# Fused adaLN block in direct Bass: Mamba scan of one 512-token chunk overlapped with the 65-expert MoE of the previous chunk, synchronised by hand

A Trainium2 kernel in raw Bass, reviewed for correctness before it was run.

## The reference

~~~python
import numpy as np
import jax
import jax.numpy as jnp
def _softmax(x, axis=-1):
    return jax.nn.softmax(x, axis=axis)
def _gelu(x):
    return jax.nn.gelu(x, approximate=True)
def _silu(x):
    return jax.nn.silu(x)
def _sigmoid(x):
    return jax.nn.sigmoid(x)
def _layernorm(x, axis=-1, eps=1e-05):
    m = jnp.mean(x, axis=axis, keepdims=True)
    v = jnp.var(x, axis=axis, keepdims=True)
    return (x - m) / jnp.sqrt(v + eps)
def _scatter_add(tgt, idx, src, axis=0):
    return tgt.at[idx].add(src)
def _segment_sum(src, seg, n):
    return jax.ops.segment_sum(src, seg, n)
kernel_name = 'mk_adaln_d1_jaxref_r8_3c0ce7'
def setup_inputs(seed: int=0):
    np.random.seed(seed)
    _w = jnp.asarray
    def _L0_attn_setup():
        import jax, jax.numpy as jnp
        import numpy as np
        BATCH, SEQ = (2, 256)
        HID = 256
        INTER = 512
        STATE = 16
        RANK = 128
        K = 4
        key = jax.random.key(seed)
        ks = jax.random.split(key, 8)
        s = 0.02
        return {'hidden_states': jax.random.normal(ks[0], (BATCH, SEQ, HID), jnp.float32), 'in_proj_w': jax.random.normal(ks[1], (2 * INTER, HID), jnp.float32) * s, 'conv_w': jax.random.normal(ks[2], (INTER, 1, K), jnp.float32) * s, 'conv_b': jnp.zeros((INTER,), jnp.float32), 'x_proj_w': jax.random.normal(ks[3], (RANK + 2 * STATE, INTER), jnp.float32) * s, 'dt_proj_w': jax.random.normal(ks[4], (INTER, RANK), jnp.float32) * s, 'dt_proj_b': jax.random.normal(ks[5], (INTER,), jnp.float32) * s, 'A_log': jnp.log(jnp.broadcast_to(jnp.arange(1, STATE + 1, dtype=jnp.float32), (INTER, STATE))), 'D': jnp.ones((INTER,), jnp.float32), 'out_proj_w': jax.random.normal(ks[6], (HID, INTER), jnp.float32) * s}
    _L0_attn_in = _L0_attn_setup()
    def _L0_ffn_setup():
        import jax, jax.numpy as jnp
        import numpy as np
        H = 256
        E = 64
        I = 64
        SI = 64
        TOP_K = 8
        B, T = (2, 64)
        key = jax.random.key(seed)
        ks = jax.random.split(key, 8)
        s = 0.02
        return {'h': jax.random.normal(ks[0], (B, T, H), jnp.float32), 'gate_w': jax.random.normal(ks[1], (E, H), jnp.float32) * s, 'gu_w': jax.random.normal(ks[2], (E, 2 * I, H), jnp.float32) * s, 'dp_w': jax.random.normal(ks[3], (E, H, I), jnp.float32) * s, 'sh_gate_w': jax.random.normal(ks[4], (SI, H), jnp.float32) * s, 'sh_up_w': jax.random.normal(ks[5], (SI, H), jnp.float32) * s, 'sh_down_w': jax.random.normal(ks[6], (H, SI), jnp.float32) * s, 'sh_gate1_w': jax.random.normal(ks[7], (1, H), jnp.float32) * s}
    _L0_ffn_in = _L0_ffn_setup()
    _L0_c = _w((lambda *s: np.random.randn(*s).astype(np.float32) * 0.05)(1, 256))
    _L0_wmod = _w((lambda *s: np.random.randn(*s).astype(np.float32) * 0.05)(256, 6 * 256) * 256 ** (-0.5))
    _d = {'L0_attn_hidden_states': _L0_attn_in['hidden_states'], 'L0_attn_in_proj_w': _L0_attn_in['in_proj_w'], 'L0_attn_conv_w': _L0_attn_in['conv_w'], 'L0_attn_conv_b': _L0_attn_in['conv_b'], 'L0_attn_x_proj_w': _L0_attn_in['x_proj_w'], 'L0_attn_dt_proj_w': _L0_attn_in['dt_proj_w'], 'L0_attn_dt_proj_b': _L0_attn_in['dt_proj_b'], 'L0_attn_A_log': _L0_attn_in['A_log'], 'L0_attn_D': _L0_attn_in['D'], 'L0_attn_out_proj_w': _L0_attn_in['out_proj_w'], 'L0_ffn_gate_w': _L0_ffn_in['gate_w'], 'L0_ffn_gu_w': _L0_ffn_in['gu_w'], 'L0_ffn_dp_w': _L0_ffn_in['dp_w'], 'L0_ffn_sh_gate_w': _L0_ffn_in['sh_gate_w'], 'L0_ffn_sh_up_w': _L0_ffn_in['sh_up_w'], 'L0_ffn_sh_down_w': _L0_ffn_in['sh_down_w'], 'L0_ffn_sh_gate1_w': _L0_ffn_in['sh_gate1_w'], 'L0_c': _L0_c, 'L0_wmod': _L0_wmod}
    _x0 = _d['L0_attn_hidden_states']
    _d['L0_attn_hidden_states'] = jax.random.normal(jax.random.fold_in(jax.random.key(seed), 1), (1, 2048, 256), dtype=_x0.dtype)
    del _x0
    return _d
def reference(L0_attn_hidden_states, L0_attn_in_proj_w, L0_attn_conv_w, L0_attn_conv_b, L0_attn_x_proj_w, L0_attn_dt_proj_w, L0_attn_dt_proj_b, L0_attn_A_log, L0_attn_D, L0_attn_out_proj_w, L0_ffn_gate_w, L0_ffn_gu_w, L0_ffn_dp_w, L0_ffn_sh_gate_w, L0_ffn_sh_up_w, L0_ffn_sh_down_w, L0_ffn_sh_gate1_w, L0_c, L0_wmod):
    def _L0_attn_ref(hidden_states, in_proj_w, conv_w, conv_b, x_proj_w, dt_proj_w, dt_proj_b, A_log, D, out_proj_w):
        import jax, jax.numpy as jnp
        import numpy as np
        BATCH, SEQ = (2, 256)
        HID = 256
        INTER = 512
        STATE = 16
        RANK = 128
        K = 4
        B, L, _ = hidden_states.shape
        proj = jnp.einsum('blh,ph->blp', hidden_states, in_proj_w)
        u, gate = jnp.split(proj, 2, axis=-1)
        uc = jnp.swapaxes(u, 1, 2)
        conv = jax.lax.conv_general_dilated(uc, conv_w, window_strides=(1,), padding=[(K - 1, 0)], dimension_numbers=('NCH', 'OIH', 'NCH'), feature_group_count=INTER)
        u = jax.nn.silu(conv + conv_b[None, :, None])
        ssm_p = jnp.einsum('bdl,pd->blp', u, x_proj_w).astype(jnp.float32)
        dt_r, Bm, Cm = jnp.split(ssm_p, [RANK, RANK + STATE], axis=-1)
        dt = jax.nn.softplus(jnp.einsum('blr,dr->bld', dt_r, dt_proj_w) + dt_proj_b)
        A = -jnp.exp(A_log)
        def step(state, xs):
            dt_t, B_t, C_t, u_t = xs
            dA = jnp.exp(dt_t[:, :, None] * A[None])
            state = dA * state + (dt_t * u_t)[:, :, None] * B_t[:, None, :]
            y = jnp.einsum('bdn,bn->bd', state, C_t)
            return (state, y)
        xs = (jnp.swapaxes(dt, 0, 1), jnp.swapaxes(Bm, 0, 1), jnp.swapaxes(Cm, 0, 1), jnp.moveaxis(u, 2, 0))
        init = jnp.zeros((B, INTER, STATE), jnp.float32)
        _, ys = jax.lax.scan(step, init, xs)
        y = jnp.moveaxis(ys, 0, 1) + jnp.swapaxes(u, 1, 2) * D[None, None, :]
        y = y * jax.nn.silu(gate)
        return jnp.einsum('bld,hd->blh', y, out_proj_w)
    def _L0_ffn_ref(h, gate_w, gu_w, dp_w, sh_gate_w, sh_up_w, sh_down_w, sh_gate1_w):
        import jax, jax.numpy as jnp
        import numpy as np
        H = 256
        E = 64
        I = 64
        SI = 64
        TOP_K = 8
        B, T = (2, 64)
        Bb, Tt, Hh = h.shape
        x = h.reshape(Bb * Tt, Hh)
        N = x.shape[0]
        logits = x @ gate_w.T
        topv, topi = jax.lax.top_k(logits, TOP_K)
        rw = jax.nn.softmax(topv.astype(jnp.float32), axis=-1).astype(x.dtype)
        W = jnp.zeros((N, E), x.dtype).at[jnp.arange(N)[:, None], topi].set(rw)
        gu = jnp.einsum('nh,eih->nei', x, gu_w)
        gate, up = (gu[..., :I], gu[..., I:])
        inter = jax.nn.silu(gate) * up
        inter_w = inter * W[:, :, None]
        out = jnp.einsum('nei,ehi->nh', inter_w, dp_w)
        sh_inter = jax.nn.silu(x @ sh_gate_w.T) * (x @ sh_up_w.T)
        sh_out = sh_inter @ sh_down_w.T
        sh_g = jax.nn.sigmoid(x @ sh_gate1_w.T)
        out = out + sh_g * sh_out
        return out.reshape(Bb, Tt, Hh)
    x = L0_attn_hidden_states
    mod = (_silu(L0_c) @ L0_wmod).reshape(L0_c.shape[0], 6, 1, -1)
    sa, ca, ga, sb, cb, gb = (mod[:, 0], mod[:, 1], mod[:, 2], mod[:, 3], mod[:, 4], mod[:, 5])
    ga = (2 * (ga >= 0) - 1) * jnp.maximum(jnp.abs(ga), 0.25)
    gb = (2 * (gb >= 0) - 1) * jnp.maximum(jnp.abs(gb), 0.25)
    h = _layernorm(x, axis=-1) * (1 + ca) + sa
    x = x + ga * _L0_attn_ref(h, L0_attn_in_proj_w, L0_attn_conv_w, L0_attn_conv_b, L0_attn_x_proj_w, L0_attn_dt_proj_w, L0_attn_dt_proj_b, L0_attn_A_log, L0_attn_D, L0_attn_out_proj_w)
    h = _layernorm(x, axis=-1) * (1 + cb) + sb
    x = x + gb * _L0_ffn_ref(h, L0_ffn_gate_w, L0_ffn_gu_w, L0_ffn_dp_w, L0_ffn_sh_gate_w, L0_ffn_sh_up_w, L0_ffn_sh_down_w, L0_ffn_sh_gate1_w)
    return x
_drawn_inputs = setup_inputs
def setup_inputs(seed=0):
    import zlib
    import numpy as np
    out = dict(_drawn_inputs(seed))
    spreads = {'L0_attn_conv_b': (0.0, 0.8), 'L0_attn_D': (1.0, 0.6)}
    factors = {'L0_attn_in_proj_w': 8.0,
     'L0_attn_conv_w': 8.0,
     'L0_attn_x_proj_w': 8.0,
     'L0_attn_dt_proj_w': 8.0,
     'L0_attn_dt_proj_b': 8.0,
     'L0_attn_A_log': 8.0,
     'L0_attn_out_proj_w': 8.0,
     'L0_ffn_gate_w': 64.0,
     'L0_ffn_gu_w': 64.0,
     'L0_ffn_dp_w': 64.0,
     'L0_ffn_sh_gate_w': 64.0,
     'L0_ffn_sh_up_w': 64.0,
     'L0_ffn_sh_down_w': 64.0,
     'L0_ffn_sh_gate1_w': 64.0,
     'L0_c': 8.0,
     'L0_wmod': 8.0}
    for name, (base, spread) in spreads.items():
        noise = np.random.default_rng([zlib.crc32(name.encode()), seed]).standard_normal(out[name].shape)
        drawn = base * np.exp(spread * noise) if base else spread * noise
        out[name] = jnp.asarray(drawn.astype(out[name].dtype))
    for name, factor in factors.items():
        out[name] = (out[name] * factor).astype(out[name].dtype)
    return out
~~~

## The kernel

A first version; none has passed the check yet.

The kernel computes the adaLN-modulated Mamba layer and the routed MoE layer in one launch. The sequence is cut into four chunks of 512 tokens, and a software pipeline runs the scan of chunk p on ScalarE, VectorE and GpSimd while TensorE runs the expert pairs of chunk p-1. Expert weights stream through four SBUF slots, the shared expert rides along as a 65th expert, and the eight PSUM banks are shared between projections, decays, gate/up products and the MoE accumulator. All ordering is by explicit semaphores whose targets are computed from the loop registers.

~~~python
from contextlib import ExitStack
import concourse.bass as bass
from concourse import mybir
P = 128
def adaln_mamba_moe(nc, x_in, in_proj, conv_w, conv_b, x_proj, dt_proj, dt_b, a_log, d_skip,
                    out_proj, router, pair_w, cond, wmod, out):
    fp32 = mybir.dt.float32
    bf16 = mybir.dt.bfloat16
    u32 = mybir.dt.uint32
    ALU = mybir.AluOpType
    ACT = mybir.ActivationFunctionType
    AX = mybir.AxisListType
    L, H = x_in.shape
    KH = H // P
    DB = conv_b.shape[1]
    TAPS = conv_w.shape[2]
    N = a_log.shape[2]
    R = dt_proj.shape[0]
    E = router.shape[2] - 1
    PAIRS = pair_w.shape[0]
    T = 512
    CH = L // T
    TT = T // P
    EPS = 1e-5
    BODY = 8
    UNITS = DB * N
    SLOTS = 4
    HALVES = 2
    LOADS = [(PAIRS + SLOTS - 1 - s) // SLOTS for s in range(SLOTS)]
    QUSES = [(PAIRS + 1) // 2, PAIRS // 2]
    GU = KH * 2 * P
    assert N == HALVES * BODY and PAIRS == SLOTS * BODY + 1 and DB == 4 and KH == 2 and R == P
    TINY = 2.0 ** -7
    CAP = 40.0
    ctx = ExitStack()
    with ctx:
        def sb(name, shape, dt=fp32):
            return ctx.enter_context(nc.sbuf_tensor(name, shape, dt))
        def sem(name):
            return ctx.enter_context(nc.semaphore(name))
        w_in = sb("w_in", [P, KH, 2 * DB * P])
        w_conv = sb("w_conv", [P, DB, TAPS])
        b_conv = sb("b_conv", [P, DB])
        w_xp = sb("w_xp", [P, DB, R + 2 * N])
        w_dt = sb("w_dt", [R, DB * P])
        b_dt = sb("b_dt", [P, DB])
        a_neg = sb("a_neg", [P, DB, N])
        d_sk = sb("d_sk", [P, DB])
        w_out = sb("w_out", [P, DB, H])
        w_rt = sb("w_rt", [P, KH, E + 1])
        ident = sb("ident", [P, P])
        zeros_bf = sb("zeros_bf", [P, T], bf16)
        c_col = sb("c_col", [P, KH])
        c_th = sb("c_th", [P, KH])
        c_rep = sb("c_rep", [P, KH, P])
        ones = sb("ones", [P, P])
        mod_col = sb("mod_col", [P, 6 * KH])
        ga_row = sb("ga_row", [P, 2, H])
        ga_tmp = sb("ga_tmp", [P, 2, H])
        gb_col = sb("gb_col", [P, KH])
        gb_tmp = sb("gb_tmp", [P, KH])
        x_tok = sb("x_tok", [P, TT, H])
        x_norm = sb("x_norm", [P, TT, H])
        x_mid = sb("x_mid", [P, TT, H])
        y_out = sb("y_out", [P, TT, H])
        stats = sb("stats", [P, TT, 6])
        mean_var = sb("mean_var", [P, TT, 2])
        rstd = sb("rstd", [P, TT])
        var_eps = sb("var_eps", [P, TT])
        newton = sb("newton", [P, TT])
        h_attn = sb("h_attn", [P, KH, T])
        h_moe = sb("h_moe", [P, KH, T])
        u_raw = sb("u_raw", [P, DB, TAPS - 1 + T])
        u = sb("u", [P, DB, T])
        z_gate = sb("z_gate", [P, DB, T])
        dt = sb("dt", [P, DB, T])
        dtu = sb("dtu", [P, DB, T])
        y = sb("y", [P, DB, T])
        dt_low = sb("dt_low", [R, T])
        bc_low = sb("bc_low", [2 * N, T])
        tmp_c = sb("tmp_c", [P, DB, T])
        b_rep = sb("b_rep", [P, HALVES, T])
        c_repl = sb("c_repl", [P, HALVES, T])
        d_bu = sb("d_bu", [P, 2, T])
        states = sb("states", [P, HALVES, DB, T])
        prod = sb("prod", [P, 2, T])
        carry = sb("carry", [P, DB, N])
        tmp_a = states[:, 0, :, :]
        tmp_b = states[:, 1, :, :]
        pw = sb("pw", [P, SLOTS, GU + H])
        w_rep = sb("w_rep", [P, SLOTS, T])
        th = sb("th", [P, 2, T])
        act1 = sb("act1", [P, 2, T])
        act2 = sb("act2", [P, 2, T])
        inter = sb("inter", [P, 2, T])
        o_fm = sb("o_fm", [P, KH, T])
        logits = sb("logits", [P, TT, E + 1])
        top8 = sb("top8", [P, TT, 8])
        knocked = sb("knocked", [P, TT, E])
        chosen = sb("chosen", [P, TT, E])
        neg_max = sb("neg_max", [P, TT])
        e_val = sb("e_val", [P, TT, E])
        sh_th = sb("sh_th", [P, TT, 1])
        e_sum = sb("e_sum", [P, TT])
        e_rec = sb("e_rec", [P, TT])
        w_tok = sb("w_tok", [P, TT, E + 2])
        w_fm = sb("w_fm", [E + 2, T])
        bc_dram = nc.dram_tensor("bc_scratch", (2 * N, T), fp32, kind="Internal").ap()
        w_dram = nc.dram_tensor("w_scratch", (E + 2, T), fp32, kind="Internal").ap()
        bank = [ctx.enter_context(nc.psum_tensor(f"bank{i}", [P, T], fp32)) for i in range(8)]
        gate_ps, up_ps, out_ps, da_ps = bank[0:2], bank[2:4], bank[4:6], bank[6:8]
        four = [bank[2], bank[3], bank[6], bank[7]]
        weights_in = sem("weights_in")
        ident_ready = sem("ident_ready")
        dve_setup = sem("dve_setup")
        silu_c_th = sem("silu_c_th")
        silu_c_rep = sem("silu_c_rep")
        mod_ready = sem("mod_ready")
        a_ready = sem("a_ready")
        waits_passed = sem("waits_passed")
        x_arrived = sem("x_arrived")
        x_free = sem("x_free")
        dve_pre = sem("dve_pre")
        dve_post = sem("dve_post")
        var1_ready, var2_ready = sem("var1_ready"), sem("var2_ready")
        ln_ready = sem("ln_ready")
        root1_ready, root2_ready = sem("root1_ready"), sem("root2_ready")
        xn_ready = sem("xn_ready")
        xnT_ready = sem("xnT_ready")
        xn2_ready = sem("xn2_ready")
        xn2T_ready = sem("xn2T_ready")
        ofm_ready = sem("ofm_ready")
        dve_setup_steps = sem("dve_setup_steps")
        h_ready = sem("h_ready")
        inproj_ready = sem("inproj_ready")
        u_evacuated = sem("u_evacuated")
        z_th_ready = sem("z_th_ready")
        hist_saved = sem("hist_saved")
        conv_ready = sem("conv_ready")
        u_th_ready = sem("u_th_ready")
        u_ready = sem("u_ready")
        z_done = sem("z_done")
        xproj_ready = sem("xproj_ready")
        dt_low_ready = sem("dt_low_ready")
        bc_ready = sem("bc_ready")
        bc_written = sem("bc_written")
        dtp_ready = sem("dtp_ready")
        capped = sem("capped")
        e_ready = sem("e_ready")
        log_ready = sem("log_ready")
        scan_in_ready = sem("scan_in_ready")
        b_arrived = [sem(f"b_arrived{i}") for i in range(HALVES)]
        c_arrived = [sem(f"c_arrived{i}") for i in range(HALVES)]
        dbu_done = [sem(f"dbu_done{i}") for i in range(HALVES)]
        da_ready = sem("da_ready")
        scan_done = [sem(f"scan_done{i}") for i in range(2)]
        prod_done = [sem(f"prod_done{i}") for i in range(HALVES)]
        acc_done = sem("acc_done")
        carry_saved = [sem(f"carry_saved{i}") for i in range(HALVES)]
        w_arrived = [sem(f"w_arrived{i}") for i in range(SLOTS)]
        wrep_arrived = [sem(f"wrep_arrived{i}") for i in range(SLOTS)]
        pair_done = [sem(f"pair_done{i}") for i in range(SLOTS)]
        gate_ready = sem("gate_ready")
        up_ready = sem("up_ready")
        th_ready = sem("th_ready")
        act1_ready = sem("act1_ready")
        gu_used = [sem(f"gu_used{i}") for i in range(2)]
        inter_ready = sem("inter_ready")
        moe_ready = sem("moe_ready")
        o_ready = sem("o_ready")
        oT_ready = sem("oT_ready")
        yout_ready = sem("yout_ready")
        stored = sem("stored")
        gated = sem("gated")
        attn_ready = sem("attn_ready")
        logits_ready = sem("logits_ready")
        negmax_ready = sem("negmax_ready")
        e_val_ready = sem("e_val_ready")
        wtok_ready = sem("wtok_ready")
        wT_ready = sem("wT_ready")
        w_fm_ready = sem("w_fm_ready")
        w_written = sem("w_written")
        block = ctx.enter_context(nc.Block())
        def wait_alone(eng, signal, value):
            eng.wait_ge(signal, value)
            eng.sem_inc(waits_passed, 1)
        SA, CA, GA, SB, CB, GB = range(6)
        def col(j, k):
            return mod_col[:, j * KH + k:j * KH + k + 1]
        def wmod_sb(k):
            return (dt, dtu)[k][:].rearrange("p d t -> p (d t)")[:, 0:6 * H]
        @block.sync
        def _(sp):
            small = [(w_in, in_proj), (w_conv, conv_w), (b_conv, conv_b), (w_xp, x_proj),
                     (w_dt, dt_proj), (b_dt, dt_b), (a_neg, a_log), (d_sk, d_skip),
                     (w_out, out_proj), (w_rt, router), (c_col, cond)]
            for k in range(KH):
                sp.dma_start(wmod_sb(k), wmod[:, k, :]).then_inc(weights_in, 16)
            for dst, src in small:
                sp.dma_start(dst[:], src).then_inc(weights_in, 16)
            def load_x(p):
                sp.wait_ge(x_free, p)
                sp.dma_start(x_tok[:], x_in[bass.ts(p, T), :].rearrange("(t p) h -> p t h", p=P)) \
                    .then_inc(x_arrived, 16)
            def write_bc(p):
                for hf in range(HALVES):
                    wait_alone(sp, b_arrived[hf], 16 * BODY * p)
                    wait_alone(sp, c_arrived[hf], 16 * BODY * p)
                sp.wait_ge(bc_ready, p + 1)
                sp.dma_start(bc_dram, bc_low[:]).then_inc(bc_written, 16)
                wait_alone(sp, bc_written, 16 * (p + 1))
            def load_state(p, i, hf):
                g = p * BODY + i
                n = i * HALVES + hf
                wait_alone(sp, dbu_done[hf], g * DB)
                sp.dma_start(b_rep[:, hf, :], bc_dram[bass.ds(n, 1), :].to_broadcast([P, T])) \
                    .then_inc(b_arrived[hf], 16)
                wait_alone(sp, prod_done[hf], g * DB)
                sp.dma_start(c_repl[:, hf, :], bc_dram[bass.ds(n + N, 1), :].to_broadcast([P, T])) \
                    .then_inc(c_arrived[hf], 16)
            def load_pair(m, j, s, before):
                wait_alone(sp, pair_done[s], m * LOADS[s] + before)
                sp.dma_start(pw[:, s, :], pair_w[bass.ds(j, 1), :, :].rearrange("a p n -> (a p) n")) \
                    .then_inc(w_arrived[s], 16)
                for e in range(2):
                    sp.dma_start(w_rep[64 * e:64 * e + 64, s, :],
                                 w_dram[bass.ds(j * 2 + e, 1), :].to_broadcast([64, T])) \
                        .then_inc(wrep_arrived[s], 16)
            def phase(p, scan, moe):
                m = p - 1
                if scan:
                    load_x(p)
                if moe:
                    sp.wait_ge(w_written, 16 * p)
                    load_pair(m, 0, 0, 0)
                if scan:
                    write_bc(p)
                with sp.Fori(0, BODY) as i:
                    for hf in range(HALVES):
                        if scan:
                            load_state(p, i, hf)
                        if moe:
                            for s in (2 * hf, 2 * hf + 1):
                                t = (s + 1) % SLOTS
                                load_pair(m, i * SLOTS + s + 1, t, i + (1 if t == 0 else 0))
                if moe:
                    for k in range(TT // 2):
                        wait_alone(sp, yout_ready, m * (TT // 2) + k + 1)
                    sp.dma_start(out[bass.ts(m, T), :].rearrange("(t p) h -> p t h", p=P), y_out[:]) \
                        .then_inc(stored, 16)
                if scan:
                    for s in range(SLOTS):
                        sp.wait_ge(wrep_arrived[s], 32 * LOADS[s] * p)
                    sp.wait_ge(w_fm_ready, p + 1)
                    sp.dma_start(w_dram, w_fm[:]).then_inc(w_written, 16)
            phase(0, True, False)
            with sp.Fori(1, CH) as p:
                phase(p, True, True)
            phase(CH, False, True)
            sp.wait_ge(stored, 16 * CH)
            sp.wait_ge(w_written, 16 * CH)
            sp.wait_ge(bc_written, 16 * CH)
        NLOAD = 16 * (KH + 11)
        @block.gpsimd
        def _(pool):
            nc.gpsimd.memset(ident[:], 0.0).then_inc(ident_ready, 1)
            pool.wait_ge(ident_ready, 1)
            nc.gpsimd.affine_select(out=ident[:], in_=ident[:], compare_op=ALU.not_equal, fill=1.0, base=0,
                                    pattern=[[-1, P]], channel_multiplier=1).then_inc(ident_ready, 1)
            def body(g):
                for hf in range(HALVES):
                    pool.wait_ge(c_arrived[hf], (g + 1) * 16)
                    for d in range(DB):
                        unit = (g * HALVES + hf) * DB + d
                        pool.wait_ge(scan_done[d % 2], (g * HALVES + hf) * 2 + d // 2 + 1)
                        nc.gpsimd.tensor_tensor(prod[:, d % 2, :], states[:, hf, d, :], c_repl[:, hf, :],
                                                ALU.mult).then_inc(prod_done[hf], 1)
                        pool.wait_ge(prod_done[hf], g * DB + d + 1)
                        nc.gpsimd.tensor_tensor(y[:, d, :], y[:, d, :], prod[:, d % 2, :],
                                                ALU.add).then_inc(acc_done, 1)
                        pool.wait_ge(acc_done, unit + 1)
            with pool.Fori(0, CH * BODY) as g:
                body(g)
        @block.scalar
        def _(act):
            act.wait_ge(weights_in, NLOAD)
            nc.scalar.activation(a_neg[:], a_neg[:], ACT.Exp).then_inc(a_ready, 1)
            nc.scalar.activation(c_th[:], c_col[:], ACT.Tanh, scale=0.5).then_inc(silu_c_th, 1)
            act.wait_ge(dve_setup, 1)
            def modulate(dst, ps, cj, sj, k, done):
                nc.scalar.activation(dst[:, k, :], ps[:], ACT.Identity, bias=col(sj, k), scale=col(cj, k)) \
                    .then_inc(done, 1)
            def root(var_ready, done, p, lns):
                act.wait_ge(var_ready, p + 1)
                nc.scalar.activation(rstd[:], var_eps[:], ACT.Ln).then_inc(ln_ready, 1)
                act.wait_ge(ln_ready, lns + 1)
                nc.scalar.activation(rstd[:], rstd[:], ACT.Exp, scale=-0.5).then_inc(done, 1)
            def pre(p):
                root(var1_ready, root1_ready, p, 2 * p)
                for k in range(KH):
                    act.wait_ge(xnT_ready, p * KH + k + 1)
                    modulate(h_attn, da_ps[k], CA, SA, k, h_ready)
                for b in range(DB):
                    act.wait_ge(inproj_ready, p * 2 * DB + b + 1)
                    if b == 0:
                        act.wait_ge(hist_saved, p + 1)
                    nc.scalar.activation(u_raw[:, b, TAPS - 1:], four[b][:], ACT.Copy).then_inc(u_evacuated, 1)
                for b in range(DB):
                    act.wait_ge(inproj_ready, p * 2 * DB + DB + b + 1)
                    nc.scalar.activation(tmp_a[:, b, :], four[b][:], ACT.Tanh, scale=0.5).then_inc(z_th_ready, 1)
                for b in range(DB):
                    act.wait_ge(conv_ready, p * DB + b + 1)
                    nc.scalar.activation(tmp_c[:, b, :], tmp_b[:, b, :], ACT.Tanh).then_inc(u_th_ready, 1)
                act.wait_ge(xproj_ready, p + 1)
                nc.scalar.activation(dt_low[:], gate_ps[0][:], ACT.Copy).then_inc(dt_low_ready, 1)
                nc.scalar.activation(bc_low[:], gate_ps[1][0:2 * N, :], ACT.Copy).then_inc(bc_ready, 1)
                act.wait_ge(capped, (p + 1) * DB)
                nc.scalar.activation(tmp_a, tmp_b, ACT.Exp).then_inc(e_ready, 1)
                act.wait_ge(e_ready, p + 1)
                nc.scalar.activation(tmp_c[:], tmp_a, ACT.Ln, bias=1.0).then_inc(log_ready, 1)
                act.wait_ge(scan_in_ready, p + 1)
            def decay(p, i, hf, d):
                g = p * BODY + i
                act.wait_ge(scan_done[d % 2], (g * HALVES + hf) * 2 + d // 2)
                nc.scalar.activation(da_ps[d % 2][:], dt[:, d, :], ACT.Exp,
                                     scale=a_neg[:, d, bass.ds(i * HALVES + hf, 1)]).then_inc(da_ready, 1)
            def pair_tanh(m, j, q):
                act.wait_ge(gate_ready, m * PAIRS + j + 1)
                nc.scalar.activation(th[:, q, :], gate_ps[q][:], ACT.Tanh, scale=0.5).then_inc(th_ready, 1)
            def save_carry(p, i, hf):
                g = p * BODY + i
                for r in range(2):
                    act.wait_ge(scan_done[r], (g * HALVES + hf + 1) * 2)
                nc.scalar.activation(carry[:, :, bass.ds(i * HALVES + hf, 1)], states[:, hf, :, T - 1:T],
                                     ACT.Copy).then_inc(carry_saved[hf], 1)
            def post(p):
                root(var2_ready, root2_ready, p, 2 * p + 1)
                for k in range(KH):
                    act.wait_ge(xn2T_ready, p * KH + k + 1)
                    modulate(h_moe, da_ps[k], CB, SB, k, moe_ready)
                act.wait_ge(negmax_ready, p + 1)
                for t in range(TT):
                    last = nc.scalar.activation(e_val[:, t, :], logits[:, t, 0:E], ACT.Exp, bias=neg_max[:, t:t + 1])
                last = nc.scalar.activation(sh_th[:], logits[:, :, E:E + 1], ACT.Tanh, scale=0.5)
                last.then_inc(e_val_ready, 1)
                act.wait_ge(wT_ready, p + 1)
                nc.scalar.activation(w_fm[:], gate_ps[1][0:E + 2, :], ACT.Copy).then_inc(w_fm_ready, 1)
            def tail(m):
                pair_tanh(m, PAIRS - 1, 0)
                for k in range(KH):
                    act.wait_ge(o_ready, m * KH + k + 1)
                    nc.scalar.activation(o_fm[:, k, :], out_ps[k][:], ACT.Copy,
                                         scale=gb_col[:, k:k + 1]).then_inc(ofm_ready, 1)
            def phase(p, scan, moe):
                if scan:
                    pre(p)
                with act.Fori(0, BODY) as i:
                    for hf in range(HALVES):
                        for r in range(2):
                            if scan:
                                decay(p, i, hf, 2 * r)
                                decay(p, i, hf, 2 * r + 1)
                            if moe:
                                pair_tanh(p - 1, i * SLOTS + 2 * hf + r, r)
                        if scan:
                            save_carry(p, i, hf)
                if moe:
                    tail(p - 1)
                if scan:
                    post(p)
            phase(0, True, False)
            with act.Fori(1, CH) as p:
                phase(p, True, True)
            phase(CH, False, True)
        @block.vector
        def _(dve):
            v = nc.vector
            class Steps:
                def __init__(self, signal, base):
                    self.signal, self.base, self.n = signal, base, 0
                def step(self, ins):
                    ins.then_inc(self.signal, 1)
                    self.n += 1
                def sync(self):
                    dve.wait_ge(self.signal, self.base + self.n)
                def sync_alone(self):
                    wait_alone(dve, self.signal, self.base + self.n)
            def norm(st, src, var_done, root_done, ready, p):
                for t in range(TT):
                    st.step(v.bn_stats(stats[:, t, :], src[:, t, :]))
                st.sync_alone()
                for t in range(TT):
                    st.step(v.bn_aggr(mean_var[:, t, :], stats[:, t, :]))
                st.sync()
                v.tensor_scalar(var_eps[:], mean_var[:, :, 1], EPS, None, ALU.add).then_inc(var_done, 1)
                dve.wait_ge(root_done, p + 1)
                st.step(v.tensor_tensor(newton[:], rstd[:], rstd[:], ALU.mult))
                st.sync()
                st.step(v.tensor_tensor(newton[:], newton[:], var_eps[:], ALU.mult))
                st.sync()
                st.step(v.tensor_scalar(newton[:], newton[:], -0.5, 1.5, ALU.mult, ALU.add))
                st.sync()
                st.step(v.tensor_tensor(rstd[:], rstd[:], newton[:], ALU.mult))
                st.sync()
                for t in range(TT):
                    last = v.tensor_scalar(x_norm[:, t, :], src[:, t, :], mean_var[:, t, 0:1], rstd[:, t:t + 1],
                                           ALU.subtract, ALU.mult)
                last.then_inc(ready, 1)
            def setup():
                st = Steps(dve_setup_steps, 0)
                st.step(v.memset(carry[:], 0.0))
                st.step(v.memset(u_raw[:], 0.0))
                st.step(v.memset(zeros_bf[:], 0.0))
                st.step(v.memset(ones[:], 1.0))
                st.step(v.memset(w_tok[:], 0.0))
                dve.wait_ge(weights_in, NLOAD)
                dve.wait_ge(silu_c_th, 1)
                st.step(v.scalar_tensor_tensor(c_col[:], c_th[:], 1.0, c_col[:], ALU.add, ALU.mult))
                st.sync()
                st.step(v.tensor_scalar(c_col[:], c_col[:], 0.5, None, ALU.mult))
                st.sync()
                for k in range(KH):
                    last = v.tensor_scalar(c_rep[:, k, :], ones[:], c_col[:, k:k + 1], None, ALU.mult)
                last.then_inc(silu_c_rep, 1)
                st.step(v.tensor_scalar(w_conv[:], w_conv[:], 0.5, None, ALU.mult))
                st.step(v.tensor_scalar(b_conv[:], b_conv[:], 0.5, None, ALU.mult))
                dve.wait_ge(a_ready, 1)
                st.step(v.tensor_scalar(a_neg[:], a_neg[:], -1.0, None, ALU.mult))
                dve.wait_ge(mod_ready, 1)
                st.step(v.tensor_copy(mod_col[:], gate_ps[0][:, 0:6 * KH]))
                st.step(v.tensor_copy(ga_row[:, 0, :], gate_ps[1][:, 0:H]))
                st.step(v.tensor_copy(ga_row[:, 1, :], gate_ps[1][:, 0:H]))
                st.sync()
                for j in (CA, CB):
                    st.step(v.tensor_scalar(mod_col[:, j * KH:j * KH + KH], mod_col[:, j * KH:j * KH + KH],
                                            1.0, None, ALU.add))
                g_col = mod_col[:, GB * KH:GB * KH + KH]
                for g, tmp, dst in ((ga_row[:], ga_tmp, ga_row), (g_col, gb_tmp, gb_col)):
                    st.step(v.tensor_scalar(tmp[:], g, 0.0, 2.0, ALU.is_ge, ALU.mult))
                    st.sync()
                    st.step(v.scalar_tensor_tensor(dst[:], g, -1.0, g, ALU.mult, ALU.max))
                    st.sync()
                    st.step(v.tensor_scalar(dst[:], dst[:], 0.25, None, ALU.max))
                    st.sync()
                    last = v.scalar_tensor_tensor(dst[:], tmp[:], -1.0, dst[:], ALU.add, ALU.mult)
                    if dst is ga_row:
                        st.step(last)
                last.then_inc(dve_setup, 1)
            NORM = 2 * TT + 4
            PRE = NORM + DB * (TAPS - 1) + 4 + 1 + DB
            def pre(p):
                st = Steps(dve_pre, p * PRE)
                v.tensor_copy(u_raw[:, :, 0:TAPS - 1], u_raw[:, :, T:T + TAPS - 1]).then_inc(hist_saved, 1)
                dve.wait_ge(x_arrived, (p + 1) * 16)
                norm(st, x_tok, var1_ready, root1_ready, xn_ready, p)
                for b in range(DB):
                    dve.wait_ge(u_evacuated, p * DB + b + 1)
                    st.step(v.tensor_scalar(tmp_b[:, b, :], u_raw[:, b, TAPS - 1:], w_conv[:, b, TAPS - 1:TAPS],
                                            b_conv[:, b:b + 1], ALU.mult, ALU.add))
                for k in range(TAPS - 1):
                    for b in range(DB):
                        dve.wait_ge(dve_pre, p * PRE + NORM + k * DB + b + 1)
                        ins = v.scalar_tensor_tensor(tmp_b[:, b, :], u_raw[:, b, k:k + T], w_conv[:, b, k:k + 1],
                                                     tmp_b[:, b, :], ALU.mult, ALU.add)
                        if k < TAPS - 2:
                            st.step(ins)
                        else:
                            ins.then_inc(conv_ready, 1)
                for b in range(DB):
                    dve.wait_ge(u_th_ready, p * DB + b + 1)
                    v.scalar_tensor_tensor(u[:, b, :], tmp_c[:, b, :], 1.0, tmp_b[:, b, :], ALU.add, ALU.mult) \
                        .then_inc(u_ready, 1)
                for b in range(DB):
                    dve.wait_ge(z_th_ready, p * DB + b + 1)
                    v.scalar_tensor_tensor(z_gate[:, b, :], tmp_a[:, b, :], 1.0, four[b][:], ALU.add, ALU.mult) \
                        .then_inc(z_done, 1)
                dve.wait_ge(u_ready, (p + 1) * DB)
                for b in range(DB):
                    v.tensor_scalar(y[:, b, :], u[:, b, :], d_sk[:, b:b + 1], None, ALU.mult)
                for b in range(DB):
                    dve.wait_ge(dtp_ready, p * DB + b + 1)
                    v.tensor_scalar(tmp_b[:, b, :], four[b][:], b_dt[:, b:b + 1], CAP, ALU.add, ALU.min) \
                        .then_inc(capped, 1)
                dve.wait_ge(e_ready, p + 1)
                st.step(v.tensor_scalar(tmp_b, tmp_a, 1.0 / 3.0, -0.5, ALU.mult, ALU.add))
                st.step(v.tensor_scalar(dtu[:].bitcast(u32), tmp_a, TINY, None, ALU.is_lt))
                st.sync()
                st.step(v.tensor_tensor(tmp_b, tmp_b, tmp_a, ALU.mult))
                st.sync()
                st.step(v.scalar_tensor_tensor(tmp_b, tmp_b, 1.0, tmp_a, ALU.add, ALU.mult))
                wait_alone(dve, log_ready, p + 1)
                st.sync_alone()
                st.step(v.copy_predicated(tmp_c[:], dtu[:].bitcast(u32), tmp_b))
                st.sync()
                for b in range(DB):
                    st.step(v.scalar_tensor_tensor(dt[:, b, :], four[b][:], b_dt[:, b:b + 1], tmp_c[:, b, :],
                                                   ALU.add, ALU.max))
                st.sync()
                assert st.n == PRE, st.n
                v.tensor_tensor(dtu[:], dt[:], u[:], ALU.mult).then_inc(scan_in_ready, 1)
                wait_alone(dve, scan_in_ready, p + 1)
            def unit(p, i, hf, d):
                g = p * BODY + i
                n = i * HALVES + hf
                if d == 0:
                    dve.wait_ge(b_arrived[hf], (g + 1) * 16)
                v.tensor_tensor(d_bu[:, d % 2, :], dtu[:, d, :], b_rep[:, hf, :], ALU.mult).then_inc(dbu_done[hf], 1)
                if d == 0:
                    dve.wait_ge(prod_done[hf], g * DB)
                    dve.wait_ge(carry_saved[hf], g)
                dve.wait_ge(da_ready, (g * HALVES + hf) * DB + d + 1)
                dve.wait_ge(dbu_done[hf], g * DB + d + 1)
                v.tensor_tensor_scan(states[:, hf, d, :], da_ps[d % 2][:], d_bu[:, d % 2, :],
                                     carry[:, d, bass.ds(n, 1)], ALU.mult, ALU.add).then_inc(scan_done[d % 2], 1)
            def pair(m, j, s, quse, arrivals):
                q = s % 2
                count = m * PAIRS + j + 1
                dve.wait_ge(th_ready, count)
                v.scalar_tensor_tensor(act1[:, q, :], th[:, q, :], 1.0, gate_ps[q][:], ALU.add, ALU.mult) \
                    .then_inc(act1_ready, 1)
                dve.wait_ge(up_ready, count)
                dve.wait_ge(act1_ready, count)
                v.tensor_tensor(act2[:, q, :], act1[:, q, :], up_ps[q][:], ALU.mult).then_inc(gu_used[q], 1)
                dve.wait_ge(wrep_arrived[s], (m * LOADS[s] + arrivals) * 32)
                dve.wait_ge(gu_used[q], m * QUSES[q] + quse)
                o = (s + 2) % SLOTS
                dve.wait_ge(pair_done[o], m * LOADS[o] + arrivals - (1 if s < 2 else 0))
                v.tensor_tensor(inter[:, q, :], act2[:, q, :], w_rep[:, s, :], ALU.mult).then_inc(inter_ready, 1)
            def tail(m):
                pair(m, PAIRS - 1, 0, QUSES[0], LOADS[0])
                dve.wait_ge(stored, m * 16)
                for k in range(TT // 2):
                    dve.wait_ge(oT_ready, m * (TT // 2) + k + 1)
                    v.tensor_tensor(y_out[:, 2 * k:2 * k + 2, :], x_mid[:, 2 * k:2 * k + 2, :],
                                    gate_ps[k][:].rearrange("p (t h) -> p t h", h=H), ALU.add) \
                        .then_inc(yout_ready, 1)
            POST = TT // 2 + NORM + 1 + 2 * TT + 5
            def post(p):
                st = Steps(dve_post, p * POST)
                dve.wait_ge(acc_done, (p + 1) * UNITS)
                for b in range(DB):
                    last = v.scalar_tensor_tensor(tmp_a[:, b, :], y[:, b, :], 0.5, z_gate[:, b, :],
                                                  ALU.mult, ALU.mult)
                last.then_inc(gated, 1)
                for k in range(TT // 2):
                    dve.wait_ge(attn_ready, p * (TT // 2) + k + 1)
                    st.step(v.tensor_tensor(x_mid[:, 2 * k:2 * k + 2, :],
                                            four[k][:].rearrange("p (t h) -> p t h", h=H), ga_row[:], ALU.mult))
                st.sync()
                for k in range(TT // 2):
                    last = v.tensor_tensor(x_mid[:, 2 * k:2 * k + 2, :], x_mid[:, 2 * k:2 * k + 2, :],
                                           x_tok[:, 2 * k:2 * k + 2, :], ALU.add)
                last.then_inc(x_free, 1)
                dve.wait_ge(x_free, p + 1)
                norm(st, x_mid, var2_ready, root2_ready, xn2_ready, p)
                dve.wait_ge(logits_ready, p + 1)
                st.step(v.tensor_copy(logits[:].rearrange("p t e -> p (t e)"), gate_ps[0][:, 0:TT * (E + 1)]))
                st.sync_alone()
                for t in range(TT):
                    st.step(v.max(top8[:, t, :], logits[:, t, 0:E]))
                st.sync_alone()
                for t in range(TT):
                    st.step(v.match_replace(knocked[:, t, :], top8[:, t, :], logits[:, t, 0:E], -3.0e38))
                v.tensor_scalar(neg_max[:], top8[:, :, 0], -1.0, None, ALU.mult).then_inc(negmax_ready, 1)
                st.sync()
                st.step(v.tensor_tensor(chosen[:], knocked[:], logits[:, :, 0:E], ALU.not_equal))
                dve.wait_ge(e_val_ready, p + 1)
                st.sync()
                st.step(v.tensor_tensor(e_val[:], e_val[:], chosen[:], ALU.mult))
                st.step(v.tensor_scalar(w_tok[:, :, E:E + 1], sh_th[:], 1.0, 0.25, ALU.add, ALU.mult))
                st.sync()
                st.step(v.tensor_reduce(e_sum[:], e_val[:], AX.X, ALU.add))
                st.sync()
                st.step(v.reciprocal(e_rec[:], e_sum[:]))
                st.sync()
                for t in range(TT):
                    last = v.tensor_scalar(w_tok[:, t, 0:E], e_val[:, t, :], e_rec[:, t:t + 1], 0.5,
                                           ALU.mult, ALU.mult)
                last.then_inc(wtok_ready, 1)
                assert st.n == POST, (st.n, POST)
            def phase(p, scan, moe):
                if scan:
                    pre(p)
                with dve.Fori(0, BODY) as i:
                    for hf in range(HALVES):
                        for r in range(2):
                            if scan:
                                unit(p, i, hf, 2 * r)
                                unit(p, i, hf, 2 * r + 1)
                            if moe:
                                s = 2 * hf + r
                                pair(p - 1, i * SLOTS + s, s, i * 2 + s // 2 + 1, i + 1)
                if moe:
                    tail(p - 1)
                if scan:
                    post(p)
            setup()
            phase(0, True, False)
            with dve.Fori(1, CH) as p:
                phase(p, True, True)
            phase(CH, False, True)
        @block.tensor
        def _(pe):
            mm = nc.tensor.matmul
            def transpose_norm(ready, done, p):
                pe.wait_ge(ready, p + 1)
                for k in range(KH):
                    for t in range(TT):
                        last = nc.tensor.transpose(da_ps[k][:, t * P:(t + 1) * P],
                                                   x_norm[:, t, k * P:(k + 1) * P], ident[:])
                    last.then_inc(done, 1)
            def setup():
                pe.wait_ge(weights_in, NLOAD)
                pe.wait_ge(silu_c_rep, 1)
                for j in range(6 * KH):
                    for k in range(KH):
                        mm(gate_ps[0][:, j:j + 1], wmod_sb(k)[:, j * P:(j + 1) * P], c_rep[:, k, 0:1],
                           start=(k == 0), stop=(k == KH - 1))
                for k in range(KH):
                    last = mm(gate_ps[1][:, 0:H], c_rep[:, k, :], wmod_sb(k)[:, GA * H:(GA + 1) * H],
                              start=(k == 0), stop=(k == KH - 1))
                last.then_inc(mod_ready, 1)
                pe.wait_ge(ident_ready, 2)
            def pre(p):
                transpose_norm(xn_ready, xnT_ready, p)
                pe.wait_ge(h_ready, (p + 1) * KH)
                for b in range(2 * DB):
                    if b >= DB:
                        pe.wait_ge(u_evacuated, p * DB + b - DB + 1)
                    for k in range(KH):
                        last = mm(four[b % DB][:], w_in[:, k, b * P:(b + 1) * P], h_attn[:, k, :],
                                  start=(k == 0), stop=(k == KH - 1))
                    last.then_inc(inproj_ready, 1)
                for b in range(DB):
                    pe.wait_ge(u_ready, p * DB + b + 1)
                    mm(gate_ps[0][:], w_xp[:, b, 0:R], u[:, b, :], start=(b == 0), stop=(b == DB - 1))
                    last = mm(gate_ps[1][0:2 * N, :], w_xp[:, b, R:R + 2 * N], u[:, b, :],
                              start=(b == 0), stop=(b == DB - 1))
                last.then_inc(xproj_ready, 1)
                pe.wait_ge(dt_low_ready, p + 1)
                for b in range(DB):
                    pe.wait_ge(z_done, p * DB + b + 1)
                    mm(four[b][:], w_dt[:, b * P:(b + 1) * P], dt_low[:], start=True, stop=True) \
                        .then_inc(dtp_ready, 1)
            def gate_up(m, s, arrivals, before):
                q = s % 2
                pe.wait_ge(w_arrived[s], (m * LOADS[s] + arrivals) * 16)
                pe.wait_ge(gu_used[q], m * QUSES[q] + before)
                for ps, o, done in ((gate_ps[q], 0, gate_ready), (up_ps[q], P, up_ready)):
                    for k in range(KH):
                        last = mm(ps[:], pw[:, s, k * 2 * P + o:k * 2 * P + o + P], h_moe[:, k, :],
                                  start=(k == 0), stop=(k == KH - 1))
                    last.then_inc(done, 1)
            def down(m, j, s, stop, done):
                pe.wait_ge(inter_ready, m * PAIRS + j + 1)
                for k in range(KH):
                    last = mm(out_ps[k][:], pw[:, s, GU + k * P:GU + (k + 1) * P], inter[:, s % 2, :],
                              start=False, stop=stop, skip_group_check=True)
                    if done is not None:
                        last.then_inc(done, 1)
                if done is None:
                    last.then_inc(pair_done[s], 1)
            def open_out(m):
                pe.wait_ge(moe_ready, (m + 1) * KH)
                for k in range(KH):
                    mm(out_ps[k][:], zeros_bf[:, 0:P], zeros_bf[:], start=True, stop=False, skip_group_check=True)
            def tail(m):
                down(m, PAIRS - 1, 0, True, o_ready)
                pe.wait_ge(ofm_ready, (m + 1) * KH)
                for t in range(TT):
                    for k in range(KH):
                        last = nc.tensor.transpose(gate_ps[t // 2][:, (t % 2) * H + k * P:(t % 2) * H + (k + 1) * P],
                                                   o_fm[:, k, t * P:(t + 1) * P], ident[:])
                    if t % 2:
                        last.then_inc(oT_ready, 1)
            def post(p, moe):
                pe.wait_ge(gated, p + 1)
                for t in range(TT):
                    for b in range(DB):
                        last = mm(four[t // 2][:, (t % 2) * H:(t % 2 + 1) * H], tmp_a[:, b, t * P:(t + 1) * P],
                                  w_out[:, b, :], start=(b == 0), stop=(b == DB - 1))
                    if t % 2:
                        last.then_inc(attn_ready, 1)
                transpose_norm(xn2_ready, xn2T_ready, p)
                pe.wait_ge(moe_ready, (p + 1) * KH)
                if moe:
                    pe.wait_ge(yout_ready, p * (TT // 2))
                W = E + 1
                for t in range(TT):
                    for k in range(KH):
                        last = mm(gate_ps[0][:, t * W:(t + 1) * W], h_moe[:, k, t * P:(t + 1) * P], w_rt[:, k, :],
                                  start=(k == 0), stop=(k == KH - 1))
                last.then_inc(logits_ready, 1)
                pe.wait_ge(wtok_ready, p + 1)
                for t in range(TT):
                    last = nc.tensor.transpose(gate_ps[1][0:E + 2, t * P:(t + 1) * P], w_tok[:, t, :], ident[:])
                last.then_inc(wT_ready, 1)
            def phase(p, scan, moe):
                m = p - 1
                if scan:
                    pre(p)
                if moe:
                    open_out(m)
                    gate_up(m, 0, 1, 0)
                    with pe.Fori(0, BODY) as i:
                        for s in range(SLOTS):
                            t = (s + 1) % SLOTS
                            gate_up(m, t, i + (2 if t == 0 else 1), i * 2 + (s + 1) // 2)
                            down(m, i * SLOTS + s, s, False, None)
                    tail(m)
                if scan:
                    post(p, moe)
            setup()
            phase(0, True, False)
            with pe.Fori(1, CH) as p:
                phase(p, True, True)
            phase(CH, False, True)
_OUT = ((1, 2048, 256), "float32")
def kernel(**inputs):
    import numpy as _np
    import concourse.bacc as _bacc
    from concourse import mybir as _mybir
    from concourse.bass_utils import run_bass_kernel_spmd as _run
    def rows(a):
        return _np.ascontiguousarray(a.reshape(a.shape[0] // 128, 128, -1).transpose(1, 0, 2))
    def cols(a):
        return _np.ascontiguousarray(a.reshape(-1, 128).T)
    a = {k: _np.asarray(x) for k, x in inputs.items()}
    gu, dp = a["L0_ffn_gu_w"], a["L0_ffn_dp_w"]
    E, I2, H = gu.shape
    inner = I2 // 2
    gate = _np.concatenate([gu[:, :inner], a["L0_ffn_sh_gate_w"][None], _np.zeros((1, inner, H), gu.dtype)])
    up = _np.concatenate([gu[:, inner:], a["L0_ffn_sh_up_w"][None], _np.zeros((1, inner, H), gu.dtype)])
    down = _np.concatenate([dp, a["L0_ffn_sh_down_w"][None], _np.zeros((1, H, inner), dp.dtype)])
    pairs = (E + 2) // 2
    def lhs(w):
        return w.reshape(pairs, 128, H // 128, 128).transpose(0, 3, 2, 1)
    gate_up = _np.stack([lhs(gate), lhs(up)], axis=3).reshape(pairs, 128, -1)
    downs = down.transpose(0, 2, 1).reshape(pairs, 128, H)
    arrays = {
        "x_in": _np.ascontiguousarray(a["L0_attn_hidden_states"].reshape(-1, H)),
        "in_proj": rows(a["L0_attn_in_proj_w"].T),
        "conv_w": rows(a["L0_attn_conv_w"].reshape(-1, a["L0_attn_conv_w"].shape[2])),
        "conv_b": cols(a["L0_attn_conv_b"]),
        "x_proj": rows(a["L0_attn_x_proj_w"].T),
        "dt_proj": _np.ascontiguousarray(a["L0_attn_dt_proj_w"].T),
        "dt_b": cols(a["L0_attn_dt_proj_b"]),
        "a_log": rows(a["L0_attn_A_log"]),
        "d_skip": cols(a["L0_attn_D"]),
        "out_proj": rows(a["L0_attn_out_proj_w"].T),
        "router": rows(_np.concatenate([a["L0_ffn_gate_w"], a["L0_ffn_sh_gate1_w"]]).T),
        "pair_w": _np.ascontiguousarray(_np.concatenate([gate_up, downs], axis=2)),
        "cond": cols(a["L0_c"].reshape(-1)),
        "wmod": rows(a["L0_wmod"]),
    }
    nc = _bacc.Bacc("TRN2", target_bir_lowering=False, num_devices=1)
    args = [nc.dram_tensor(n, x.shape, _mybir.dt.from_np(x.dtype), kind="ExternalInput").ap()
            for n, x in arrays.items()]
    shape, dtype = _OUT
    out = nc.dram_tensor("out_0_dram", shape, _mybir.dt.from_np(_np.dtype(dtype)), kind="ExternalOutput").ap()
    adaln_mamba_moe(nc, *args, out.rearrange("b l h -> (b l) h"))
    r = _run(nc, [arrays], core_ids=[0])
    return r.results[0]["out_0_dram"]
~~~

## The check

The check is the build for the chip, then a run in the instruction-level simulator with its race detector on. The run must end, and the outputs must be finite and agree with the reference within bounds. The ways it can end:

A. it passes
B. a data race: two accesses to the same memory (SBUF, PSUM or DRAM) that nothing orders, a PSUM bank conflict among them
C. a semaphore race: a wait that different increments can meet, or an increment or clear that is not ordered with a wait and can change what the wait sees
D. deadlock or hang: instructions wait on each other for ever, whether the build finds the cycle, the simulator stops, or the run times out
E. NaN or inf turns up in an output or on the way
F. wrong values: finite, but they differ from the reference by more than the check allows
G. a read of memory that was never written or still holds another tile's data, or an access out of bounds
H. the build refuses the kernel: no space, an operand or instruction that the hardware rules do not allow, or a check of the builder such as low-precision accumulation
I. the chip stops the program with an error

## The review, before the run

Constants: CH=4, BODY=8, PAIRS=33, `LOADS`=[9,8,8,8], `QUSES`=[17,16].

**PSUM banks shared between the projection and the MoE (least trusted).** `four = [bank[2], bank[3], bank[6], bank[7]]` overlaps `up_ps` (`bank[2:4]`) and `da_ps` (`bank[6:8]`). At the end of `pre(p)`, TensorE writes the dt projection into `four[b]`. VectorE reads it twice: for `capped`, and much later in `v.scalar_tensor_tensor(dt[:, b, :], four[b][:], ...)`, after the Exp, the polynomial, the Ln and the predicated copy.

For the `da_ps` half, ScalarE is held by `act.wait_ge(scan_in_ready, p + 1)`. TensorE has no such wait. With p=1, m=0, after its last `dtp_ready` matmul it meets these waits:
- `open_out(0)` waits for `moe_ready >= 2`, met in `post(0)`.
- `gate_up(0, 0, 1, 0)` waits for `w_arrived[0] >= 16`. SP issues that load before `write_bc(p)`, behind only `x_free`, `w_written` and `pair_done[0] >= 0`.
- It also waits for `gu_used[0] >= 0`.

None depends on VectorE's reads in `pre(1)`. The `up_ps[0]` matmul therefore overwrites bank 2 with nothing ordering it after either read of `four[0]`. It comes only two bf16 and two fp32 matmuls after the projection, while the second VectorE read sits behind several 2048-element passes. This is an unordered write against a read, and dt would take wrong values.

Bank 3 has the same gap. `w_arrived[1]` follows `bc_ready`, but `bc_ready` precedes `capped`. `gate_ps` is covered: bank 0 by `dt_low_ready`, bank 1 by `bc_ready` through SP.

**Slot counters.** `down` increments `pair_done[s]` only `if done is None`. The tail calls `down(m, PAIRS - 1, 0, True, o_ready)`, so slot 0 gets 8 increments per MoE phase. The waits use `m * LOADS[0]`, which is 9 per phase. At p=2, `load_pair(1, 0, 0, 0)` waits for `pair_done[0] >= 9` with 8 present. SP stops, and TensorE then waits for `w_arrived[0] >= 160` with 144 present. That is a second fault, a certain hang, one chunk after the bank overlap.

**Checked and found sound.**
- Setup: 13 loads give 208, equal to `NLOAD`. wmod parked in `dt`/`dtu` is consumed before `mod_ready`.
- Step totals: `NORM`=12, `PRE` and `POST` match the steps issued.
- Scan: `scan_done` gets two increments per parity per half. Decay, Pool and `save_carry` targets agree.
- `carry`: the save of `(p,i,hf)` is covered by the count that the next chunk's unit waits for.
- States reused as `tmp_a`: Pool is closed by `acc_done`; the last half-0 carry read is closed by ScalarE order through `da_ready`.
- `b_rep`/`c_repl`: one DMA in flight per semaphore, behind `dbu_done` and `prod_done`.
- DRAM scratch: rewrites wait for `b_arrived`, `c_arrived` and `wrep_arrived`; reads wait for `bc_written` and `w_written`.
- `gu_used`: `i * 2 + (s + 1) // 2` equals the earlier uses of each bank.
- MoE accumulator: opened by a full-bank zero matmul, then `start=False`. Per the Trainium skill's "PSUM — Partial Sum Buffer", that start clears the written-bits of the whole bank before the groups add.
- Other groups sharing a bank run one after another.
- Space: about 187 KiB per partition and eight full banks.
- Layouts: `pair_w` packing matches the `k * 2 * P + o` slices; the padding expert has zero weight from the `w_tok` memset.
- Numerics: silu by tanh with the halves folded in, softplus with cap and small-argument series, Newton-corrected rstd.
- Initial contents: `carry`, `u_raw`, `w_tok` and `zeros_bf` are set before use.

**Order of failure.** The bank overlap occurs in chunk 1 and the hang in chunk 2, so a detector that reports on access sees the race first. If reports waited for the end of the run, the hang would show instead.

Chances: A 1%, B 70%, C 3%, D 20%, E 1%, F 1%, G 1%, H 3%, I 0%.

Forecast: B

## The result

The version failed with a data race.

~~~text
PsumBankConflict: PSUM bank conflict (core 0): DVE READ(bank2) and the earlier PE WRITE(bank2) both use PSUM bank 2, partitions 0-31, and nothing orders them: the earlier instruction is PE instruction #140 and engine DVE is only synchronized with PE instructions through #131. Two engines may not access one 2048-byte PSUM bank within the same 32-partition quadrant at the same time, reads included and whether or not their bytes overlap (here partitions 0-127 on PE and 0-127 on DVE): the bank is one single-ported RAM per partition and the hardware does not arbitrate. On trn2 the NEFF runs to completion and NRT reports TRAINIUM_NC_ERROR_TYPE_PSUM_COLLISION (NRT_EXEC_COMPLETED_WITH_ERR, code 1004), a colliding read can return corrupted data and a colliding Activation or DVE write is mostly dropped; measured for every pairing of a PE write, an Activation read or write and a DVE read or write in one block, clean across quadrants and across banks. Order the two with a semaphore wait, or put them on different banks. (neuron-cc's scheduler fences such pairs, in a pass concourse does not run; Tile serializes the accesses to each PSUM bank.)
Prior Instruction I-2218 :  PE Matmult out=[dt.float32@bank2_set:[[512, 128], [1, 512]]] in=[dt.float32@h_moe_set+512:[[1024, 128], [1, 512]], dt.float32@pw_set+384:[[3072, 128], [1, 128]]] start_tensor_calc=False stop_tensor_calc=True tile_size=(128, 128) tile_position=(0, 0)  update:S[up_ready]++1
Current Instruction I-1502 : DVE TensorScalarPtr wait:S[dtp_ready]>=R[DVE_tmp_1414] out=[dt.float32@states_set+2048:[[4096, 128], [1, 512]]] in=[dt.float32@bank2_set:[[512, 128], [1, 512]], dt.float32@b_dt_set:[[4, 128], [1, 1]], 40] op0=AluOpType.add reverse0=False op1=AluOpType.min reverse1=False apply_transpose=False is_tensor_scalar_addr=False is_scalar_tensor_tensor=False is_tensor_tensor_scan=False negate_second_output=False  update:S[capped]++1
~~~

## The repair

A later version passed the same check. Against the failing version:

~~~diff
--- before.py
+++ after.py
@@ -250,7 +250,7 @@
                         .then_inc(stored, 16)
                 if scan:
                     for s in range(SLOTS):
-                        sp.wait_ge(wrep_arrived[s], 32 * LOADS[s] * p)
+                        wait_alone(sp, wrep_arrived[s], 32 * LOADS[s] * p)
                     sp.wait_ge(w_fm_ready, p + 1)
                     sp.dma_start(w_dram, w_fm[:]).then_inc(w_written, 16)
             phase(0, True, False)
@@ -671,6 +671,8 @@
                     for k in range(KH):
                         last = nc.tensor.transpose(gate_ps[t // 2][:, (t % 2) * H + k * P:(t % 2) * H + (k + 1) * P],
                                                    o_fm[:, k, t * P:(t + 1) * P], ident[:])
+                        if t == 0 and k == 0:
+                            last.then_inc(pair_done[0], 1)
                     if t % 2:
                         last.then_inc(oT_ready, 1)
             def post(p, moe):
@@ -700,6 +702,10 @@
                 if scan:
                     pre(p)
                 if moe:
+                    if scan:
+                        pe.wait_ge(scan_in_ready, p + 1)
+                    else:
+                        pe.wait_ge(w_fm_ready, p)
                     open_out(m)
                     gate_up(m, 0, 1, 0)
                     with pe.Fori(0, BODY) as i:
~~~

## Which parts matter

Each of these was run through the same check:

- only the part of the repair at lines 253 to 253 (from `sp.wait_ge(wrep_arrived[s], 32 * LOADS[s] * p)`) of the failing version: failed with a data race, as before
- only the part of the repair at lines 674 to 674 (from `if t % 2:`) of the failing version: failed with a data race, as before
- only the part of the repair at lines 703 to 703 (from `open_out(m)`) of the failing version: deadlocked ("DeadlockException: Deadlock detected! / simulate(): machine quiescent with 7 timeline(s) still parked — deadlock: /   core 0 I-151: parked on SemWait { wait: SyncWait { sync_type: semaphore, id: 163, ant_name: Some("pair_done0"), wait_mode: sem_ge_reg, wait_value: None, wait_reg: Some("SP_tmp_148") }, receive_overhead_ns: 0 }")
- the repair without its part at lines 253 to 253 (from `sp.wait_ge(wrep_arrived[s], 32 * LOADS[s] * p)`) of the failing version: passed the check
- the repair without its part at lines 674 to 674 (from `if t % 2:`) of the failing version: deadlocked ("DeadlockException: Deadlock detected! / simulate(): machine quiescent with 7 timeline(s) still parked — deadlock: /   core 0 I-155: parked on SemWait { wait: SyncWait { sync_type: semaphore, id: 163, ant_name: Some("pair_done0"), wait_mode: sem_ge_reg, wait_value: None, wait_reg: Some("SP_tmp_152") }, receive_overhead_ns: 0 }")
- the repair without its part at lines 703 to 703 (from `open_out(m)`) of the failing version: failed with a data race, as before

## Why

**The race.** `four = [bank[2], bank[3], bank[6], bank[7]]` and `gate_ps, up_ps, out_ps, da_ps = bank[0:2], bank[2:4], bank[4:6], bank[6:8]` give bank 2 two uses, as `four[0]` and as `up_ps[0]`.

At the end of `pre(p)` TensorE writes the dt projection into `four[b]` and posts `dtp_ready`. VectorE reads that bank at `v.tensor_scalar(tmp_b[:, b, :], four[b][:], b_dt[:, b:b + 1], CAP, ALU.add, ALU.min)`, and again in the `scalar_tensor_tensor` that writes `dt[:, b, :]`. TensorE meanwhile goes on to `open_out(m)` and `gate_up(m, 0, 1, 0)`. Their waits are on `moe_ready`, `w_arrived[0]` and `gu_used[0]`, and none of them follows from VectorE's reads in the same `pre(p)`.

**The message.** The prior instruction reads `pw_set+384` and `h_moe_set+512`. With s=0, k=1 and o=P, the offset `k * 2 * P + o` is 384, so this is the second up matmul of slot 0. The current instruction writes `states_set+2048`, which is `tmp_b` with b=0. It is the first VectorE read, the one that posts `capped`.

Matmuls and transposes can be counted from 1:
- `setup()` issues 26, `pre(0)` 36 and `post(0)` 36, which makes 98.
- `pre(1)` issues 36 more, and its four dt projections are #131 to #134.
- `open_out(0)` takes #135 and #136, the gate pair #137 and #138, the up pair #139 and #140.

This matches the printed #140, and #131 is the projection that `dtp_ready` orders with the b=0 read. The conflict is therefore in the first trip of the chunk loop, p=1. In the simulated order TensorE had already overwritten the projection when VectorE came to read it.

**A second fault behind it.** `down` posts `pair_done[s]` only `if done is None`, and the tail passes `o_ready`. Slot 0 thus receives 8 increments per MoE phase, while the waits use `m * LOADS[0]`, which is 9 per phase.

In phase p=2, SP reaches `load_pair(1, 0, 0, 0)` before `write_bc(2)` and waits for 9 with 8 posted. TensorE's next `pair_done[0]` increment lies in the MoE loop of that phase, after `gate_up(1, 0, 1, 0)`. That call waits for `w_arrived[0]` at 160, with 144 posted, and the missing 16 come from the load on which SP is parked. SP waits for TensorE, and TensorE waits for SP. The deadlock message names `pair_done0` and an SP register but prints no value; 9 against 8 is arithmetic.

**The repair.** `pe.wait_ge(scan_in_ready, p + 1)` before `open_out(m)` removes the race. VectorE posts `scan_in_ready` on the `dtu` product, after `st.sync()` has covered the last reads of `four[b]`. This is a real ordering, and it covers bank 3 as well. Alone it ends in the deadlock, and the repair without this part still races.

The increment of `pair_done[0]` on the tail's first transpose removes the deadlock. That transpose comes after the wait on `ofm_ready`, which follows both `o_ready` matmuls, so slot 0 has truly been consumed. Alone it still races, and the repair without it deadlocks.

The `wait_alone` at line 253 has nothing to do with either fault: the repair passes without it.

**Not settled.** The branch `pe.wait_ge(w_fm_ready, p)` was run only together with the `scan_in_ready` wait. By reading it looks redundant, since slot 0's load already follows `w_written`, which follows `w_fm_ready`; leaving it out was not run.

## On a chip

Yes. The code lets TensorE overwrite the dt projection before VectorE reads it, which would give wrong dt values, and the Trainium skill's "PSUM — Partial Sum Buffer" says that a TensorE write overlapping a VectorE read on one bank and quadrant ends with status 1004 and mostly wrong data for the reader. Which of the two happens depends on timing. By the slot count above, this version would then hang at p=2 and time out rather than return. No chip run is shown.

## The review in hindsight

The forecast was right, and the tool named the bank (2) that the review had named, while the chunk, also the one that the review had named, follows from counting to its #140; bank 3 does not appear in the message. The deciding step was to list every wait that TensorE meets between the dt projection and the first up matmul, and then to state "None depends on VectorE's reads in `pre(1)`." It found the asymmetry by comparing engines: ScalarE was held by `scan_in_ready`, and TensorE had no such wait.

The review put its stress on the late read, which "sits behind several 2048-element passes". The tool already objected at the first read, the one that posts `capped`. The review had included that one with "either read of `four[0]`", so nothing was missed.

The slot count of 8 against 9 was also right, and so was the order of the two faults: the run with only the `scan_in_ready` wait deadlocked on `pair_done0`.

## What to carry to other kernels

Where one PSUM bank serves two stages under two names, list every engine that reads it in the first stage, and for each find the wait that holds the next writer until the last of those reads. A wait that holds one engine at the stage boundary does not by itself hold another.
For a slot counter, count the increments of every use, the peeled last one included, against the per-phase constant in the waits. A first fault can hide a second: here the race stopped the run one chunk before the hang.
